# A change to a kernel

A Trainium2 kernel in raw Bass. Each change is traced through the code before it is run; then its result is given, and at the end why.

## The inputs

The reference program's inputs, by name, type and shape:

~~~text
x: float32 [50000, 96]
src: int32 [25000]
dst: int32 [25000]
edge_attr_4: float32 [25000, 4]
edge_attr_96: float32 [25000, 96]
L0_gnn_W_edge: float32 [96, 96]
L0_gnn_b_edge: float32 [96]
L0_gnn_eps: float32 []
L0_gnn_W1: float32 [96, 96]
L0_gnn_b1: float32 [96]
L0_gnn_W2: float32 [96, 96]
L0_gnn_b2: float32 [96]
L1_gnn_W_node: float32 [96, 96]
L1_gnn_b_node: float32 [96]
L1_gnn_g_node: float32 [96]
L1_gnn_beta_node: float32 [96]
L1_gnn_W_edge: float32 [4, 96]
L1_gnn_b_edge: float32 [96]
L1_gnn_g_edge: float32 [96]
L1_gnn_beta_edge: float32 [96]
L1_gnn_W_msg: float32 [288, 96]
L1_gnn_b_msg: float32 [96]
L1_gnn_g_msg: float32 [96]
L1_gnn_beta_msg: float32 [96]
~~~

## The kernel

This version passes the check below. Parts that the changes do not touch are left out, as marked.

~~~python
from contextlib import ExitStack
import concourse.bass as bass
from concourse import mybir
FP32 = mybir.dt.float32
BF16 = mybir.dt.bfloat16
INT32 = mybir.dt.int32
ALU = mybir.AluOpType
ACT = mybir.ActivationFunctionType
AX = mybir.AxisListType
P = 128
NODES, EDGES, C, CE = 50000, 25000, 96, 4
LN_EPS = BN_EPS = 1e-5
# ... lines 13 to 18 left out
TILES = NT + 1
# ... lines 20 to 29 left out
def done(g):
    return g + 1 + START
def ago(g, n):
    return g + 1 + START - n
def landed(turn):
    return 16 * (turn + 1)
def pairs_landed(g, pair=0):
    return 16 * (g * 2 + pair)
class Step:
    def __init__(self, it, pos, unroll, count=None):
        self.it, self.pos, self.unroll, self.count = it, pos, unroll, count
    def group(self, lag):
        return self.it * self.unroll + (self.pos - lag)
    def slot(self, lag, depth=2):
        return (self.pos - lag) % depth
    def turn(self, lag, depth=2):
        return self.it * (self.unroll // depth) + (self.pos - lag) // depth
    def live(self, lag):
        return self.count is None or 0 <= self.group(lag) < self.count
    def last(self, lag):
        return self.count is not None and self.group(lag) == self.count - 1
    def again(self, lag, n=2):
        return self.count is None or self.group(lag) >= n
def run_steps(eng, count, lag, step, unroll):
    first, last = lag // unroll + 1, count // unroll
    for t in range(first * unroll):
        step(Step(t // unroll, t % unroll, unroll, count))
# ... lines 57 to 59 left out
    for t in range(last * unroll, count + lag):
        step(Step(t // unroll, t % unroll, unroll, count))
def settle_waits(eng, mark):
    eng.sem_inc(mark, 1)
class Phase:
# ... lines 65 to 76 left out
    def sem(self, name):
        return self.stack.enter_context(self.nc.semaphore(f"{self.name}_{name}"))
    def sems(self, name, n=2):
        return [self.sem(f"{name}{i}") for i in range(n)]
    def count(self, name):
        s = self.sem(name)
        self.counts.append(s)
        return s
# ... lines 85 to 91 left out
def tiles(g, n=G):
    return span(g * G, n)
def per_tile(a):
    return a.rearrange("p (t o) -> p t o", o=1).broadcast_to([P, a.shape[1], C])
def edge_phase_0(nc, d, k):
    with Phase(nc, "e0") as ph:
# ... lines 98 to 104 left out
        S = ph.sb("same_dst", [P, 2, G, 2 * P])
# ... lines 106 to 115 left out
        rs = ph.sb("rstd", [P, 2, 3 * G])
# ... lines 117 to 127 left out
        gidx = ph.sb("gather_idx", [P, 4, G], INT32)
# ... lines 129 to 133 left out
        const_in, idx_in = ph.sem("const_in"), ph.sem("idx_in")
        zero_made, agg0_zeroed = ph.sem("zero_made"), ph.sem("agg0_zeroed")
        masks_made, masks_filled = ph.sem("masks_made"), ph.sem("masks_filled")
        rows_made, ones_made = ph.sem("rows_made"), ph.sem("ones_made")
        ea_in, ea4_in, dr_in, x_in = (ph.sems(n) for n in ("ea_in", "ea4_in", "dr_in", "x_in"))
        xs_in, scattered = ph.sems("xs_in", 4), ph.sems("scattered")
        gidx_made = ph.count("gidx_made")
        bn_made, halves_made, dif2_made, var_made = (ph.count(n) for n in ("bn_made", "halves_made", "dif2_made", "var_made"))
        std_made, rs_made, nb_made = ph.count("std_made"), ph.count("rs_made"), ph.count("nb_made")
        h_made, msg_made = ph.count("h_made"), ph.count("msg_made")
        S_made, earlier_made, dup_made = ph.count("S_made"), ph.count("earlier_made"), ph.count("dup_made")
        shift_made, srow_made, sidx_made = ph.count("shift_made"), ph.count("srow_made"), ph.count("sidx_made")
        pre_made, ef_made, tot_made = ph.count("pre_made"), ph.count("ef_made"), ph.count("tot_made")
        efr_made, efst_made, tot_out = ph.count("efr_made"), ph.count("efst_made"), ph.count("tot_out")
        pool_mark, dve_mark = ph.sem("pool_mark"), ph.sem("dve_mark")
# ... lines 149 to 153 left out
        with nc.Block() as block:
# ... lines 155 to 182 left out
                with sp.Fori(0, ZN) as i:
                    sp.dma_start(flat[:, bass.ds(i * ZW, ZW)], zero[:, :]).then_inc(agg0_zeroed, 16)
                sp.dma_start(flat[:, ZN * ZW:TILES * C1], zero[:, 0:TILES * C1 - ZN * ZW]).then_inc(agg0_zeroed, 16)
                for t in range(2, 4):
                    step(Step(0, t, 4, EG))
                with sp.Fori(1, EG // 4) as it:
                    for pos in range(4):
                        step(Step(it, pos, 4))
                for t in range(EG // 4 * 4, EG + 1):
                    step(Step(t // 4, t % 4, 4, EG))
            @block.gpsimd
            def _(pool):
                ph.prime(pool)
                pool.memset(zero[:, :], 0.0).then_inc(zero_made, 1)
                pool.memset(k.ident[:, :], 0.0).then_inc(masks_filled, 1)
                pool.memset(first[:, :, :], 1.0).then_inc(masks_filled, 1)
                pool.memset(msg[:, :, :, C:C1], 1.0).then_inc(ones_made, 1)
                pool.wait_ge(masks_filled, 2)
                pool.affine_select(out=k.ident[:, :], in_=k.ident[:, :], compare_op=ALU.not_equal, fill=1.0,
                                   base=0, pattern=[[-1, P]], channel_multiplier=1).then_inc(masks_made, 1)
                for u in range(2):
                    pool.affine_select(out=first[:, u, :], in_=first[:, u, :], compare_op=ALU.is_gt, fill=0.0,
                                       base=u * P, pattern=[[-1, 2 * P]], channel_multiplier=1).then_inc(masks_made, 1)
                for u in range(2):
                    pool.iota(dumpi[:, u:G:2], pattern=[[0, G // 2]], base=DUMP + u, channel_multiplier=TILES).then_inc(masks_made, 1)
                def gather(t, j):
                    s = t.slot(0, 4)
                    if j == 0:
                        pool.wait_ge(gidx_made, done(t.group(0)))
                        pool.wait_ge(h_made, ago(t.group(0), 4))
                        settle_waits(pool, pool_mark)
                    pool.indirect_dma_start(out=xs[:, s, j, :], out_offset=None, in_=xrows,
                                            in_offset=bass.IndirectOffsetOnAxis(ap=gidx[:, s, j:j + 1], axis=0)).then_inc(xs_in[s], 16)
                def scatter(t, j):
                    g = t.group(5)
                    if j == 0:
                        pool.wait_ge(tot_out, done(g))
                        pool.wait_ge(sidx_made, done(g))
                        if not t.again(5, 1):
                            pool.wait_ge(agg0_zeroed, 16 * (ZN + 1))
                    if j == 2 or j == 0 and t.again(5, 1):
                        for u in range(2):
                            pool.wait_ge(scattered[u], pairs_landed(g, j // 2))
                        settle_waits(pool, pool_mark)
                    pool.indirect_dma_start(out=aggrows, out_offset=bass.IndirectOffsetOnAxis(ap=sidx[:, t.slot(5), j:j + 1], axis=0),
                                            in_=tot[:, t.slot(5), j, :], in_offset=None, compute_op=ALU.add,
                                            bounds_check=P * TILES - 1, oob_is_err=True).then_inc(scattered[j % 2], 16)
                def step(t):
                    for half in range(2):
                        if t.live(5):
                            for j in (2 * half, 2 * half + 1):
                                scatter(t, j)
                        if t.live(0):
                            for j in (2 * half, 2 * half + 1):
                                gather(t, j)
                steps(pool, step)
                for u in range(2):
                    pool.wait_ge(scattered[u], pairs_landed(EG))
            @block.vector
            def _(dve):
                V = nc.vector
                V.memset(eaT[C:C1, :, :], 1.0).then_inc(ones_made, 1)
                dve.wait_ge(idx_in, 32)
                n = 0
                for of, to in ((srci, k.src_row), (dsti, k.dst_row)):
                    V.tensor_scalar(lo[:, :], of[:, :], P - 1, None, ALU.bitwise_and).then_inc(rows_made, 1)
                    V.tensor_scalar(hi[:, :], of[:, :], 7, None, ALU.logical_shift_right).then_inc(rows_made, 1)
                    dve.wait_ge(rows_made, n + 2)
                    V.scalar_tensor_tensor(to[:, :], lo[:, :], float(TILES), hi[:, :], ALU.mult, ALU.add).then_inc(rows_made, 1)
                    n += 3
                    dve.wait_ge(rows_made, n)
                V.tensor_copy(k.dst_f[:, :], dsti[:, :])
                dve.wait_ge(masks_made, 5)
                V.tensor_copy(dumpf[:, :], dumpi[:, :]).then_inc(rows_made, 1)
                dve.wait_ge(rows_made, n + 1)
                V.tensor_tensor(dump[:, :].rearrange("p (g j) -> p g j", j=G),
                                dumpf[:, :].rearrange("p (o j) -> p o j", o=1).broadcast_to([P, EG, G]),
                                k.dst_row[:, :].rearrange("p (g j) -> p g j", j=G), ALU.subtract).then_inc(rows_made, 1)
                dve.wait_ge(const_in, 16 * 12)
                V.tensor_scalar(k.one_eps[:, :], k.one_eps[:, :], 1.0, None, ALU.add)
# ... lines 263 to 268 stand in the diff
                        V.reciprocal(rs[:, s, :], sd[:, s, :]).then_inc(rs_made, 1)
                        dve.wait_ge(rs_made, done(g))
                        V.scalar_tensor_tensor(nb[:, s, :], mean2[:, s, 0:G], -0.5, rs[:, s, 0:G], ALU.mult, ALU.mult).then_inc(nb_made, 1)
                        V.tensor_scalar(k.mean[:, span(g * 2 * G, 2 * G)], mean2[:, s, G:3 * G], 0.5, None, ALU.mult)
                        V.tensor_scalar(k.rstd[:, span(g * 2 * G, 2 * G)], rs[:, s, G:3 * G], k.one_eps[:, :], None, ALU.mult)
                    if t.live(4):
                        g, s = t.group(4), t.slot(4)
                        dve.wait_ge(srow_made, done(g))
                        if t.again(4):
                            for u in range(2):
# ... lines 279 to 286 stand in the diff
                        dve.wait_ge(xs_in[t.slot(2, 4)], 16 * G * (t.turn(2, 4) + 1))
                        for j in range(G):
                            V.bn_stats(bn[:, s, j, :, :], xs[:, t.slot(2, 4), j, :])
                        for j in range(2 * G):
                            last = V.bn_stats(bn[:, s, G + j, :, :], k.R[:, span(g * 2 * G + j, 1), :])
                        last.then_inc(bn_made, 1)
                    if t.live(3):
                        g, s = t.group(3), t.slot(3)
                        dve.wait_ge(dr_in[s], landed(t.turn(3)))
                        dve.wait_ge(tot_made, ago(g, 2))
                        for j in range(G):
                            pair = dr[:, s, (j // 2) * 2 * P:(j // 2 + 1) * 2 * P]
                            last = V.tensor_scalar(S[:, s, j, :], pair, k.dst_f[:, span(g * G + j, 1)], None, ALU.is_equal)
                        last.then_inc(S_made, 1)
                    if t.live(2):
                        g, s = t.group(2), t.slot(2)
                        dve.wait_ge(bn_made, done(g))
                        V.tensor_tensor(mean2[:, s, :], bn[:, s, :, 0, 1], bn[:, s, :, 1, 1], ALU.add)
                        V.tensor_tensor(dif[:, s, :], bn[:, s, :, 0, 1], bn[:, s, :, 1, 1], ALU.subtract)
                        V.tensor_tensor(sq[:, s, :], bn[:, s, :, 0, 2], bn[:, s, :, 1, 2], ALU.add).then_inc(halves_made, 1)
                        dve.wait_ge(halves_made, done(g))
                        V.tensor_tensor(dif2[:, s, :], dif[:, s, :], dif[:, s, :], ALU.mult).then_inc(dif2_made, 1)
                        dve.wait_ge(dif2_made, done(g))
                        V.scalar_tensor_tensor(var4[:, s, :], sq[:, s, :], 4.0 / C, dif2[:, s, :], ALU.mult, ALU.add).then_inc(var_made, 1)
                    if t.live(3):
                        g, s = t.group(3), t.slot(3)
                        for j in range(G):
                            n = (j % 2 + 1) * P
                            at = (j // 2) * 2 * P
                            last = V.scalar_tensor_tensor(junk[:, j, 0:n], dr[:, s, at:at + n], k.dst_f[:, span(g * G + j, 1)],
                                                          first[:, j % 2, 0:n], ALU.is_equal, ALU.mult, accum_out=earlier[:, s, j:j + 1])
                        last.then_inc(earlier_made, 1)
                        dve.wait_ge(earlier_made, done(g))
                        V.tensor_scalar(dup[:, s, :], earlier[:, s, :], 0.0, None, ALU.is_gt).then_inc(dup_made, 1)
                        dve.wait_ge(efr_made, done(g))
                        V.bn_stats(k.ef_bn[:, span(g, 1), :], efT[:, s, 0:EW_LAST if t.last(3) else W]).then_inc(efst_made, 1)
                        dve.wait_ge(dup_made, done(g))
                        V.tensor_tensor(shift[:, s, :], dup[:, s, :], dump[:, tiles(g)], ALU.mult).then_inc(shift_made, 1)
                        dve.wait_ge(shift_made, done(g))
                        V.tensor_tensor(k.scatter_row[:, tiles(g)], shift[:, s, :], k.dst_row[:, tiles(g)], ALU.add).then_inc(srow_made, 1)
                steps(dve, step)
            @block.scalar
            def _(act):
                A = nc.scalar
                act.wait_ge(rows_made, 9)
                def step(t):
                    if t.live(3):
                        g, s = t.group(3), t.slot(3)
                        act.wait_ge(nb_made, done(g))
                        act.wait_ge(pre_made, ago(g, 2))
                        for j in range(G):
                            last = A.activation(h[:, s, j, :], xs[:, t.slot(3, 4), j, :], ACT.Relu, bias=nb[:, s, j:j + 1], scale=rs[:, s, j:j + 1])
                        last.then_inc(h_made, 1)
                    if t.live(4):
                        g, s = t.group(4), t.slot(4)
                        act.wait_ge(tot_made, done(g))
                        if t.again(4):
                            for u in range(2):
                                act.wait_ge(scattered[u], pairs_landed(g - 1))
                        A.copy(tot[:, s, :, :], ps_tot[s][:, :, :]).then_inc(tot_out, 1)
                    if t.live(3):
                        g, s = t.group(3), t.slot(3)
                        act.wait_ge(pre_made, done(g))
                        act.wait_ge(tot_made, ago(g, 2))
                        A.activation(msg[:, s, :, 0:C], ps_pre[s][:, :, :], ACT.Relu).then_inc(msg_made, 1)
                    if t.live(2):
                        g, s = t.group(2), t.slot(2)
                        act.wait_ge(var_made, done(g))
                        act.wait_ge(rs_made, ago(g, 2))
                        A.activation(sd[:, s, :], var4[:, s, :], ACT.Sqrt, bias=k.ln_eps[:, :], scale=0.25).then_inc(std_made, 1)
                        act.wait_ge(ef_made, done(g))
                        act.wait_ge(efst_made, ago(g, 2))
                        A.activation(efT[:, s, :], ps_ef[s][:, :], ACT.Relu, bias=k.b_ef[:, :]).then_inc(efr_made, 1)
                steps(act, step)
            @block.tensor
            def _(pe):
                T = nc.tensor
                pe.wait_ge(const_in, 16 * 12)
                pe.wait_ge(masks_made, 5)
                pe.wait_ge(ones_made, 2)
                def step(t):
                    if t.live(4):
                        g, s = t.group(4), t.slot(4)
                        pe.wait_ge(S_made, done(g))
                        pe.wait_ge(msg_made, done(g))
                        pe.wait_ge(tot_out, ago(g, 2))
                        for j in range(G):
                            for u in range(2):
                                i = j // 2 * 2 + u
                                last = T.matmul(ps_tot[s][:, j, :], S[:, s, i, (j % 2) * P:(j % 2 + 1) * P], msg[:, s, i, :],
                                                start=(u == 0), stop=(u == 1))
                        last.then_inc(tot_made, 1)
                    if t.live(2):
                        g, s = t.group(2), t.slot(2)
                        pe.wait_ge(ea4_in[s], landed(t.turn(2)))
                        pe.wait_ge(efr_made, ago(g, 2))
                        T.matmul(ps_ef[s][:, :], k.w_ef[:, :], ea4T[:, s, :], start=True, stop=True).then_inc(ef_made, 1)
                    if t.live(3):
                        g, s = t.group(3), t.slot(3)
                        pe.wait_ge(ea_in[s], landed(t.turn(3)))
                        pe.wait_ge(msg_made, ago(g, 2))
                        pe.wait_ge(h_made, done(g))
                        for j in range(G):
                            T.matmul(ps_pre[s][:, j, :], eaT[:, s, j * P:(j + 1) * P], k.w_e0[:, :], start=True, stop=False)
                            last = T.matmul(ps_pre[s][:, j, :], k.ident[:, :], h[:, s, j, :], start=False, stop=True)
                        last.then_inc(pre_made, 1)
                steps(pe, step)
def node_phase(nc, d, k):
    with Phase(nc, "n0") as ph:
        h0 = ph.sb("h0", [P, 2, G, C])
        agg = ph.sb("agg", [P, 4, G, C1])
        hhT = ph.sb("hhT", [UROWS, 2, W])
        r1T = ph.sb("r1T", [C1, 2, W])
        bn = ph.sb("bn", [P, 2, G, 6])
        mv = ph.sb("mean_var", [P, 2, G, 2])
        nm = ph.sb("less_mean", [P, 2, G])
        sd = ph.sb("std", [P, 2, G])
        rs = ph.sb("rstd", [P, 2, G])
        h1 = ph.sb("h1", [P, 4, G, C])
        zero = ph.sb("zero", [P, 2 * G, C])
        efmv = ph.sb("ef_mean_var", [C, 2])
        efsd = ph.sb("ef_std", [C, 1])
        efa = ph.sb("ef_scale", [C, 1])
        fold = ph.sb("ef_fold", [C, C1])
        ps_T = [ph.ps(f"T{s}", [C1, W]) for s in range(2)]
        ps_1 = [ph.ps(f"w1{s}", [C, W]) for s in range(2)]
        ps_2 = [ph.ps(f"w2{s}", [P, G, C]) for s in range(2)]
        ps_f = ph.ps("fold", [C1, C])
        setup = ph.sem("setup")
        std_ef, fold_made, zero_made, ones_made = (ph.sem(n) for n in ("std_ef", "fold_made", "zero_made", "ones_made"))
        agg_in, h1_out, rows_out = ph.sems("agg_in", 4), ph.sems("h1_out", 4), ph.sems("rows_out")
        agg1_zeroed = ph.sem("agg1_zeroed")
# ... lines 419 to 425 stand in the diff
            run_steps(eng, NG, LAG, step, 4)
        with nc.Block() as block:
            @block.sync
            def _(sp):
                sp.wait_ge(zero_made, 1)
                sp.dma_start(d["agg1"][:, NT:TILES, :], zero[:, 0:TILES - NT, :]).then_inc(agg1_zeroed, 16)
                sp.dma_start(d["h1"][:, NT:TILES, :], zero[:, 0:TILES - NT, :]).then_inc(agg1_zeroed, 16)
# ... lines 433 to 439 stand in the diff
                        sp.wait_ge(T_made, ago(g, 4))
                        sp.dma_start(agg[:, s, :, :], d["agg0"][:, tiles(g), :]).then_inc(agg_in[s], 16)
                        if t.pos % 2 == 0:
                            sp.dma_start(d["agg1"][:, tiles(g, 2 * G), :], zero[:, :, :]).then_inc(agg1_zeroed, 16)
                    if t.live(5):
                        g, s = t.group(5), t.slot(5)
                        sp.wait_ge(hhT_made, done(g))
                        sp.dma_start(d["uT"][DEGREE:UROWS, span(g * W, W)], hhT[DEGREE:UROWS, s, :]).then_inc(rows_out[s], 16)
                steps(sp, step)
                sp.wait_ge(agg1_zeroed, 16 * (NG // 2 + 2))
                for s in range(4):
                    sp.wait_ge(h1_out[s], landed(-(-(NG - s) // 4)))
                for s in range(2):
                    sp.wait_ge(rows_out[s], landed(NG // 2))
            @block.gpsimd
            def _(pool):
                ph.prime(pool)
                for out in h1_out + rows_out:
                    pool.sem_inc(out, 16)
                pool.memset(zero[:, :, :], 0.0).then_inc(zero_made, 1)
                def step(t):
                    if t.live(2):
                        g, s = t.group(2), t.slot(2, 4)
                        pool.wait_ge(h0_made, done(g))
                        pool.wait_ge(agg_in[s], landed(t.turn(2, 4)))
                        pool.tensor_tensor(agg[:, s, :, 0:C], h0[:, t.slot(2), :, :], agg[:, s, :, 0:C], ALU.add).then_inc(hh_made, 1)
                    if t.live(0):
# ... lines 467 to 472 stand in the diff
                A = nc.scalar
                act.wait_ge(setup, 1)
                A.activation(efsd[:, :], efmv[:, 1:2], ACT.Sqrt, bias=k.ln_eps[0:C, :]).then_inc(std_ef, 1)
                act.wait_ge(ones_made, 2)
                def step(t):
                    if t.live(9):
                        g, s = t.group(9), t.slot(9)
                        act.wait_ge(nm_made, done(g))
                        act.wait_ge(rs_made, ago(g, 2))
                        A.activation(sd[:, s, :], mv[:, s, :, 1], ACT.Sqrt, bias=k.ln_eps[:, :]).then_inc(std_made, 1)
                        act.wait_ge(h1_out[t.slot(9, 4)], landed(t.turn(9, 4)))
                        for j in range(G):
                            last = A.activation(h1[:, t.slot(9, 4), j, :], k.R[:, span(g * G + j, 1), :], ACT.Relu, bias=nm[:, s, j:j + 1])
                        last.then_inc(relu_made, 1)
                    if t.live(4):
                        g, s = t.group(4), t.slot(4)
                        act.wait_ge(T_made, done(g))
                        act.wait_ge(w1_made, ago(g, 2))
                        act.wait_ge(rows_out[s], landed(t.turn(4)))
                        A.copy(hhT[0:C1, s, :], ps_T[s][:, :]).then_inc(hhT_made, 1)
                    if t.live(6):
                        g, s = t.group(6), t.slot(6)
                        act.wait_ge(w1_made, done(g))
                        act.wait_ge(w2_made, ago(g, 2))
                        A.activation(r1T[0:C, s, :], ps_1[s][:, :], ACT.Relu, bias=k.b1[:, :]).then_inc(r1_made, 1)
                steps(act, step)
            @block.vector
            def _(dve):
                V = nc.vector
                V.memset(r1T[C:C1, :, :], 1.0).then_inc(ones_made, 1)
                V.memset(hhT[C:UROWS, :, :], 1.0).then_inc(ones_made, 1)
                V.bn_aggr(efmv[:, :], k.ef_bn[:, :, :]).then_inc(setup, 1)
                dve.wait_ge(std_ef, 1)
                V.reciprocal(efa[:, :], efsd[:, :]).then_inc(setup, 1)
                dve.wait_ge(setup, 2)
                V.tensor_tensor(efa[:, :], efa[:, :], k.bn_gb[:, 2:3], ALU.mult).then_inc(setup, 1)
                dve.wait_ge(setup, 3)
                V.tensor_scalar(fold[:, 0:C], k.ident[0:C, 0:C], efa[:, :], None, ALU.mult)
                V.tensor_tensor(fold[:, C:C1], efmv[:, 0:1], efa[:, :], ALU.mult).then_inc(setup, 1)
                dve.wait_ge(setup, 4)
                V.tensor_tensor(fold[:, C:C1], k.bn_gb[:, 3:4], fold[:, C:C1], ALU.subtract).then_inc(setup, 1)
                dve.wait_ge(fold_made, 1)
                V.tensor_copy(k.w_ef_msg[0:C, :], ps_f[0:C, :])
                V.tensor_tensor(k.w_ef_msg[C:C1, :], ps_f[C:C1, :], k.b_msg[C:C1, :], ALU.add)
                def step(t):
                    if t.live(8):
                        g, s = t.group(8), t.slot(8)
                        dve.wait_ge(w2_made, done(g))
                        V.tensor_tensor(k.R[:, tiles(g), :], ps_2[s][:, :, :], k.R[:, tiles(g), :], ALU.add).then_inc(x1_made, 1)
                    if t.live(1):
                        g, s = t.group(1), t.slot(1)
                        dve.wait_ge(less_made, done(g))
                        V.scalar_tensor_tensor(h0[:, s, :, :], h0[:, s, :, :], 0.0, per_tile(k.rstd[:, tiles(g)]), ALU.max, ALU.mult).then_inc(h0_made, 1)
                    if t.live(8):
                        g, s = t.group(8), t.slot(8)
                        dve.wait_ge(x1_made, done(g))
                        settle_waits(dve, dve_mark)
                        for j in range(G):
                            last = V.bn_stats(bn[:, s, j, :], k.R[:, span(g * G + j, 1), :])
                        last.then_inc(bn_made, 1)
# ... lines 533 to 538 stand in the diff
                        dve.wait_ge(bn_made, done(g))
                        dve.wait_ge(relu_made, ago(g, 2))
                        settle_waits(dve, dve_mark)
# ... lines 542 to 552 stand in the diff
                        V.tensor_scalar(nm[:, s, :], mv[:, s, :, 0], -1.0, None, ALU.mult).then_inc(nm_made, 1)
                steps(dve, step)
            @block.tensor
            def _(pe):
                T = nc.tensor
                pe.wait_ge(setup, 5)
                T.matmul(ps_f[:, :], fold[:, :], k.w_msg[:, 2, :], start=True, stop=True).then_inc(fold_made, 1)
                pe.wait_ge(ones_made, 2)
                def step(t):
                    if t.live(7):
                        g, s = t.group(7), t.slot(7)
                        pe.wait_ge(r1_made, done(g))
                        pe.wait_ge(x1_made, ago(g, 2))
                        for j in range(G):
                            last = T.matmul(ps_2[s][:, j, :], r1T[:, s, j * P:(j + 1) * P], k.w2[:, :], start=True, stop=True)
                        last.then_inc(w2_made, 1)
                    if t.live(3):
                        g, s = t.group(3), t.slot(3)
                        pe.wait_ge(hh_made, done(g))
                        pe.wait_ge(hhT_made, ago(g, 2))
                        for j in range(G):
                            last = T.transpose(ps_T[s][:, j * P:(j + 1) * P], agg[:, t.slot(3, 4), j, :], k.ident[:, :])
                        last.then_inc(T_made, 1)
                    if t.live(5):
                        g, s = t.group(5), t.slot(5)
                        pe.wait_ge(hhT_made, done(g))
                        pe.wait_ge(r1_made, ago(g, 2))
                        T.matmul(ps_1[s][:, :], k.w1[:, :], hhT[0:C, s, :], start=True, stop=True).then_inc(w1_made, 1)
                steps(pe, step)
def edge_phase_1(nc, d, k):
    with Phase(nc, "e1") as ph:
        hs = ph.sb("h_src", [P, 4, G, C])
        hd = ph.sb("h_dst", [P, 4, G, C])
        ea4T = ph.sb("ea4T", [CE, 2, W])
        dr = ph.sb("dst_row", [P, 2, W], INT32)
        hsT = ph.sb("h_srcT", [C, W])
        hdT = ph.sb("h_dstT", [C, W])
        efT = ph.sb("efT", [C1, W])
        msg = ph.sb("msg", [P, 2, G, C1])
        S = ph.sb("same_dst", [P, 2, G, 2 * P])
        tot = ph.sb("tot", [P, 2, G, C])
        gidx = ph.sb("gather_idx", [P, 4, 2, G], INT32)
        sidx = ph.sb("scatter_idx", [P, 2, G], INT32)
        h1 = ph.sb("h1", [P, 2, G, C])
        h1T = ph.sb("h1T", [C, 2, W])
        uT = ph.sb("uT", [C, 2, W])
        nothing = ph.sb("nothing", [P, C1])
        ps_s = ph.ps("sT", [C, W])
        ps_d = ph.ps("dT", [C, W])
        ps_ef = ph.ps("ef", [C, W])
        ps_m = ph.ps("m", [P, G, C])
        ps_tot = ph.ps("tot", [P, G, C])
        ps_hT = ph.ps("hT", [C, W])
        ps_u = ph.ps("u", [C, W])
        ps_gram = ph.ps("gram", [C, C1])
        ones_made, nothing_made = ph.sem("ones_made"), ph.sem("nothing_made")
        ea4_in, dr_in, scattered = (ph.sems(n) for n in ("ea4_in", "dr_in", "scattered"))
        hs_in, hd_in = ph.sems("hs_in", 4), ph.sems("hd_in", 4)
        h1_in, uT_out = ph.sems("h1_in"), ph.sems("uT_out")
        gidx_made, sidx_made, S_made, sT_out, dT_out = (ph.count(n) for n in ("gidx_made", "sidx_made", "S_made", "sT_out", "dT_out"))
        s_made, d_made, ef_made, ef_out = (ph.count(n) for n in ("s_made", "d_made", "ef_made", "ef_out"))
        m_made, msg_made, tot_made, tot_out = (ph.count(n) for n in ("m_made", "msg_made", "tot_made", "tot_out"))
        hT_made, hT_out, u_made, uT_made, ubn_made = (ph.count(n) for n in ("hT_made", "hT_out", "u_made", "uT_made", "ubn_made"))
        gram_made = ph.sem("gram_made")
        pool_mark, dve_mark = ph.sem("pool_mark"), ph.sem("dve_mark")
        hrows = d["h1"].rearrange("p t c -> (p t) c")
        aggrows = d["agg1"].rearrange("p t c -> (p t) c")
        LAG = 4
        def steps(eng, step):
            run_steps(eng, EG, LAG, step, 4)
        with nc.Block() as block:
            @block.sync
            def _(sp):
                def step(t):
                    if t.live(2):
                        for v in range(2):
                            u = t.group(2) * 2 + v
                            sp.wait_ge(uT_made, done(u))
                            sp.dma_start(d["uT"][0:C, span(u * W, W)], uT[:, v, :]).then_inc(uT_out[v], 16)
                    if t.live(0):
                        g, s = t.group(0), t.slot(0)
                        for v in range(2):
                            u = g * 2 + v
                            sp.wait_ge(hT_made, ago(u, 2))
                            sp.dma_start(h1[:, v, :, :], d["h1"][:, tiles(u), :]).then_inc(h1_in[v], 16)
# ... lines 638 to 645 left out
            def _(pool):
# ... lines 647 to 651 left out
                def gather(t, j):
                    g, s = t.group(0), t.slot(0, 4)
                    if j == 0:
                        pool.wait_ge(gidx_made, done(g))
# ... lines 656 to 658 left out
                    for v, (to, got) in enumerate(((hs, hs_in), (hd, hd_in))):
                        pool.indirect_dma_start(out=to[:, s, j, :], out_offset=None, in_=hrows,
                                                in_offset=bass.IndirectOffsetOnAxis(ap=gidx[:, s, v, j:j + 1], axis=0)).then_inc(got[s], 16)
                def scatter(t, j):
# ... lines 663 to 666 left out
                    if j == 2 or j == 0 and t.again(4, 1):
# ... lines 668 to 685 left out
            def _(dve):
                V = nc.vector
                V.memset(efT[C:C1, :], 1.0).then_inc(ones_made, 1)
                def indices(t):
                    g, s = t.group(0), t.slot(0, 4)
                    if t.again(0, 4):
                        dve.wait_ge(hs_in[s], 16 * G * t.turn(0, 4))
                        dve.wait_ge(hd_in[s], 16 * G * t.turn(0, 4))
                        settle_waits(dve, dve_mark)
                    V.tensor_copy(gidx[:, s, 0, :], k.src_row[:, tiles(g)])
                    V.tensor_copy(gidx[:, s, 1, :], k.dst_row[:, tiles(g)]).then_inc(gidx_made, 1)
                def step(t):
# ... lines 698 to 710 left out
                    if t.live(2):
                        dve.wait_ge(dr_in[s], landed(t.turn(2)))
# ... lines 713 to 717 left out
                    if t.live(3):
                        g, s = t.group(3), t.slot(3)
                        if t.again(3):
# ... lines 721 to 723 left out
                        V.tensor_copy(sidx[:, s, :], k.scatter_row[:, tiles(g)]).then_inc(sidx_made, 1)
# ... lines 725 to 734 left out
            def _(act):
                A = nc.scalar
                def step(t):
# ... lines 738 to 749 left out
                    if t.live(3):
                        g, s = t.group(3), t.slot(3)
                        act.wait_ge(tot_made, done(g))
                        if t.again(3):
# ... lines 754 to 765 left out
            def _(pe):
# ... lines 767 to 774 left out
                def node_T(t, v):
# ... lines 776 to 778 left out
                    transposes(ps_hT, h1, v, hT_made)
# ... lines 780 to 784 left out
                def step(t):
# ... lines 786 to 795 left out
                    if t.live(2):
                        g, s = t.group(2), t.slot(2, 4)
                        pe.wait_ge(hs_in[s], 16 * G * (t.turn(2, 4) + 1))
                        pe.wait_ge(sT_out, ago(g, 1))
                        transposes(ps_s, hs, s, s_made)
                        pe.wait_ge(hd_in[s], 16 * G * (t.turn(2, 4) + 1))
                        pe.wait_ge(dT_out, ago(g, 1))
                        transposes(ps_d, hd, s, d_made)
                        pe.wait_ge(ea4_in[t.slot(2)], landed(t.turn(2)))
# ... lines 805 to 829 left out
def final_phase(nc, d, k):
    with Phase(nc, "f") as ph:
# ... lines 832 to 846 left out
        setup, std_made, fold_made = (ph.sem(n) for n in ("setup", "std_made", "fold_made"))
        agg_in, uT_in, y_out = ph.sems("agg_in", 4), ph.sems("uT_in", 4), ph.sems("y_out", 4)
        scaled, ps_made, sum_made, y_made = (ph.count(n) for n in ("scaled", "ps_made", "sum_made", "y_made"))
        pool_mark, dve_mark = ph.sem("pool_mark"), ph.sem("dve_mark")
# ... lines 851 to 854 left out
        with nc.Block() as block:
            @block.sync
            def _(sp):
                def step(t):
                    if t.live(0):
                        g, s = t.group(0), t.slot(0, 4)
                        sp.wait_ge(y_made, ago(g, 4))
                        sp.dma_start(agg[:, s, :, :], d["agg1"][:, tiles(g), :]).then_inc(agg_in[s], 16)
# ... lines 863 to 878 left out
            def _(dve):
# ... lines 880 to 887 left out
                V.tensor_scalar(st[:, 1, 0:1], k.gram[:, C:C1], 1.0 / EDGES, None, ALU.mult)
                settle(V.tensor_tensor(tmp[:, :], k.gram[:, 0:C], k.ident[0:C, 0:C], ALU.mult))
                settle(V.reduce_sum(st[:, 1, 1:2], tmp[:, :], AX.X))
                settle(V.tensor_tensor(sd[:, 1:2], st[:, 1, 0:1], st[:, 1, 0:1], ALU.mult))
                settle(V.scalar_tensor_tensor(st[:, 1, 1:2], st[:, 1, 1:2], 1.0 / EDGES, sd[:, 1:2], ALU.mult, ALU.subtract))
                dve.wait_ge(std_made, 1)
                settle(V.reciprocal(scale[:, :], sd[:, :]))
                settle(V.tensor_tensor(scale[:, :], scale[:, :], k.bn_gb[:, 0:5:4], ALU.mult))
                settle(V.tensor_tensor(shift[:, :], st[:, :, 0], scale[:, :], ALU.mult))
                settle(V.tensor_tensor(shift[:, :], k.bn_gb[:, 1:6:4], shift[:, :], ALU.subtract))
                V.tensor_scalar(fold[:, 0:C], k.ident[0:C, 0:C], scale[:, 0:1], None, ALU.mult)
# ... lines 899 to 906 left out
                def step(t):
                    if t.live(3):
                        g, s = t.group(3), t.slot(3, 4)
                        dve.wait_ge(ps_made, done(g))
                        dve.wait_ge(y_out[s], landed(t.turn(3, 4)))
                        V.tensor_tensor(y[:, s, :, :], ps_y[t.slot(3)][:, :, :], k.R[:, tiles(g), :], ALU.add).then_inc(sum_made, 1)
                    if t.live(2):
                        g, s = t.group(2), t.slot(2, 4)
                        dve.wait_ge(agg_in[s], landed(t.turn(2, 4)))
                        V.tensor_tensor(agg[:, s, :, :], agg[:, s, :, :], a_rows, ALU.mult).then_inc(scaled, 1)
                steps(dve, step)
            @block.scalar
            def _(act):
                A = nc.scalar
                act.wait_ge(setup, 4)
                A.activation(sd[:, :], st[:, :, 1], ACT.Sqrt, bias=k.ln_eps[0:C, :]).then_inc(std_made, 1)
                def step(t):
                    if t.live(5):
                        g, s = t.group(5), t.slot(5, 4)
                        act.wait_ge(y_made, done(g))
                        act.dma_start(d["out"][:, tiles(g), :], y[:, s, :, :]).then_inc(y_out[s], 16)
# ... lines 928 to 931 left out
            def _(pe):
# ... lines 933 to 937 left out
                def step(t):
                    if t.live(2):
                        g, s = t.group(2), t.slot(2, 4)
                        pe.wait_ge(uT_in[s], landed(t.turn(2, 4)))
# ... lines 942 to 946 left out
def gnn_kernel(nc, d):
    with Phase(nc, "all") as ph:
# ... lines 949 to 952 left out
        k.src_row = ph.sb("src_row", [P, ET], INT32)
# ... lines 954 to 978 left out
def kernel(x, src, dst, edge_attr_4, edge_attr_96, L0_gnn_W_edge, L0_gnn_b_edge, L0_gnn_eps, L0_gnn_W1, L0_gnn_b1,
# ... lines 980 to 1020 left out
    d["h1"] = nc.dram_tensor("h1", (P, TILES, C), FP32, kind="Internal").ap()
# ... lines 1022 to 1026 left out
~~~

## The check

Each version is built for the chip and then run in the instruction-level simulator with its race detector on. The run must end, and the outputs must be finite and agree with the reference within bounds. A version can fail by a data race, a semaphore race, a deadlock, NaN or inf, wrong values, a read of memory that it has not written, or a refusal by the build. The simulator fills memory that was never written with NaN and refuses most reads of bytes that still belong to an earlier tile.

## Change 1, to the kernel above

~~~diff
--- before.py
+++ after.py
@@ -263,6 +263,8 @@
                 V.memset(k.ln_eps[:, :], LN_EPS).then_inc(rows_made, 1)
                 dve.wait_ge(rows_made, n + 3)
                 def step(t):
+                    if t.live(0):
+                        V.tensor_copy(gidx[:, t.slot(0, 4), :], k.src_row[:, tiles(t.group(0))]).then_inc(gidx_made, 1)
                     if t.live(3):
                         g, s = t.group(3), t.slot(3)
                         dve.wait_ge(std_made, done(g))
@@ -279,8 +281,6 @@
                                 dve.wait_ge(scattered[u], pairs_landed(g - 1))
                         settle_waits(dve, dve_mark)
                         V.tensor_copy(sidx[:, s, :], k.scatter_row[:, tiles(g)]).then_inc(sidx_made, 1)
-                    if t.live(0):
-                        V.tensor_copy(gidx[:, t.slot(0, 4), :], k.src_row[:, tiles(t.group(0))]).then_inc(gidx_made, 1)
                     if t.live(2):
                         g, s = t.group(2), t.slot(2)
                         dve.wait_ge(x_in[s], landed(t.turn(2)))
@@ -419,7 +419,8 @@
         less_made, h0_made, hh_made = ph.count("less_made"), ph.count("h0_made"), ph.count("hh_made")
         T_made, hhT_made, w1_made, r1_made = (ph.count(n) for n in ("T_made", "hhT_made", "w1_made", "r1_made"))
         w2_made, x1_made, bn_made, mv_made = (ph.count(n) for n in ("w2_made", "x1_made", "bn_made", "mv_made"))
-        nm_made, std_made, relu_made, rs_made, h1_made = (ph.count(n) for n in ("nm_made", "std_made", "relu_made", "rs_made", "h1_made"))
+        nm_made, std_made, relu_made, rs_made = (ph.count(n) for n in ("nm_made", "std_made", "relu_made", "rs_made"))
+        h1_made = [ph.sem(f"h1_made{s}") for s in range(2)]
         pool_mark, dve_mark, act_mark = ph.sem("pool_mark"), ph.sem("dve_mark"), ph.sem("act_mark")
         LAG = 11
         def steps(eng, step):
@@ -433,7 +434,7 @@
                 def step(t):
                     if t.live(11):
                         g, s = t.group(11), t.slot(11, 4)
-                        sp.wait_ge(h1_made, done(g))
+                        sp.wait_ge(h1_made[t.slot(11)], t.turn(11) + 1)
                         sp.dma_start(d["h1"][:, tiles(g), :], h1[:, s, :, :]).then_inc(h1_out[s], 16)
                     if t.live(0):
                         g, s = t.group(0), t.slot(0, 4)
@@ -467,6 +468,11 @@
                         g, s = t.group(0), t.slot(0)
                         pool.wait_ge(hh_made, ago(g, 2))
                         pool.tensor_tensor(h0[:, s, :, :], k.R[:, tiles(g), :], per_tile(k.mean[:, tiles(g)]), ALU.subtract).then_inc(less_made, 1)
+                    if t.live(10) and not t.slot(10):
+                        g, s = t.group(10), t.slot(10)
+                        pool.wait_ge(relu_made, done(g))
+                        pool.wait_ge(rs_made, done(g))
+                        pool.tensor_tensor(h1[:, t.slot(10, 4), :, :], h1[:, t.slot(10, 4), :, :], per_tile(rs[:, s, :]), ALU.mult).then_inc(h1_made[s], 1)
                 steps(pool, step)
             @block.scalar
             def _(act):
@@ -533,6 +539,8 @@
                     if t.live(10):
                         g, s = t.group(10), t.slot(10)
                         dve.wait_ge(std_made, done(g))
+                        if t.again(10):
+                            dve.wait_ge(h1_made[s], t.turn(10))
                         V.reciprocal(rs[:, s, :], sd[:, s, :]).then_inc(rs_made, 1)
                     if t.live(8):
                         g, s = t.group(8), t.slot(8)
@@ -542,11 +550,11 @@
                         for j in range(G):
                             last = V.bn_aggr(mv[:, s, j, :], bn[:, s, j, :])
                         last.then_inc(mv_made, 1)
-                    if t.live(10):
+                    if t.live(10) and t.slot(10):
                         g, s = t.group(10), t.slot(10)
                         dve.wait_ge(relu_made, done(g))
                         dve.wait_ge(rs_made, done(g))
-                        V.tensor_tensor(h1[:, t.slot(10, 4), :, :], h1[:, t.slot(10, 4), :, :], per_tile(rs[:, s, :]), ALU.mult).then_inc(h1_made, 1)
+                        V.tensor_tensor(h1[:, t.slot(10, 4), :, :], h1[:, t.slot(10, 4), :, :], per_tile(rs[:, s, :]), ALU.mult).then_inc(h1_made[s], 1)
                     if t.live(8):
                         g, s = t.group(8), t.slot(8)
                         dve.wait_ge(mv_made, done(g))
~~~

### Trace

1. The hunks in order.
   - e0, DVE step: the copy of `k.src_row` into `gidx[:, slot4, :]` with `gidx_made` moves from after the `sidx` copy to the top of the step.
   - n0, semaphores: `h1_made` leaves the `ph.count` family and becomes two `ph.sem` semaphores.
   - n0, SP: the h1 store waits on `h1_made[t.slot(11)]` for `t.turn(11) + 1`.
   - n0, Pool: a new multiply of `h1` by `rs` for even groups.
   - n0, DVE: an extra wait before the reciprocal into `rs`; the multiply is limited to odd groups and increments `h1_made[s]`.

2. Does the earlier `gidx` write overtake the gathers that read that slot? At step t the copy writes slot t%4, last read by the gathers of group t-4. DVE waits `xs_in[t.slot(2, 4)]` for `16 * G * (t.turn(2, 4) + 1)` in its group(2) block, so group t-4 was awaited in step t-2. For t=4, slot 0: step 2 awaited group 0, all G gathers of 16 each. For t=20, step 18 awaited group 16. The gathers share one semaphore, and the total is the full sum, so none is pending. The next gather on that slot is held by `gidx_made`, which this copy raises, so later increments cannot fill the count. The last live copy is at the last edge group and has the same distance. Closed by the `xs_in` wait.

3. Does an earlier `gidx_made` let Pool overwrite `xs` too soon? `gather` also waits `h_made, ago(t.group(0), 4)`: h of group g-4 is made. The ACT read of `xs` is that instruction itself. The DVE `bn_stats` read lies behind `bn_made`, `var_made`, `std_made`, `rs_made` and `nb_made`, which h waits for. Closed. At the first step `dve.wait_ge(rows_made, n + 3)` stands before the copy, with n=6, so `src_row` exists. The neighbours of the copy are the `srow_made` tensor_tensor of the step before and the reciprocal after `std_made`; neither touches `gidx`.

4. Did the old place supply an order through the `scattered` waits that Pool now lacks? Pool scatters group t-5 after waiting on `tot_out`, `sidx_made` and the earlier `scattered` totals itself. The DVE wait `pairs_landed(g - 1)` with g=t-4 is 32(t-5), and Pool issues group t-5 only after waiting for that same total. The counts remain ordered, and the waits before the `sidx` copy are unchanged.

5. Index arithmetic of the new semaphores. SP at step 11 (it=2, pos=3): group 0, slot (-8)%2=0, turn 4+(-4)=0, wait 1. At step 12 (it=3, pos=0): group 1, slot (-11)%2=1, turn 6+(-6)=0, wait 1. At step 53 (it=13, pos=1): group 42, slot 0, turn 26-5=21, wait 22; even groups 0 to 42 are 22 multiplies. So group = 2*turn + slot and the wait matches. Without priming, the value starts at the plain semaphore's zero, as `agg_in` assumes; the count matches because no START is in the new waits. The lines of `Phase` that clear or prime are left out, but the printed unprimed semaphores of this phase are waited from zero in the same way.

6. Who increments each one? Pool runs under `not t.slot(10)`, DVE under `t.slot(10)`; both test a Python integer. So `h1_made[0]` has only Pool and `h1_made[1]` only DVE as its source. Was any old user of `h1_made` with START left over? The printed node phase has only the SP wait, which was changed. No wait can be met by different increments.

7. New Pool multiply: does it read finished data? `h1[:, t.slot(10, 4)]` is written by ACT, whose last activation raises `relu_made`; Pool waits `relu_made, done(g)`. The Trainium skill (TensorE page) states that ACT is strict FIFO, so the last of the G activations closes the earlier ones. `rs` is written by the DVE reciprocal with `rs_made`, waited for with `done(g)`. All operands are in SBUF, so the rule that GpSimd cannot touch PSUM is kept. `per_tile(rs[:, s, :])` has shape [P, G, C], like h1. Its neighbour on Pool writes `h0`, reading `k.R` and `k.mean`; it shares no bytes with h1 or rs, and the operands of both start at partition 0, so each Q7 core keeps to the same partitions in both, and the lack of a barrier between Q7 cores is harmless for this pair.

8. Can `rs` be overwritten while Pool still reads it? DVE writes `rs[:, s]` for group g; Pool reads it for g-2 when g is even. The new wait is `h1_made[s] >= t.turn(10)` under `t.again(10)`. Groups 0 and 1 (steps 10 and 11, still unrolled) skip it. In `run_steps`, first = 11//4+1 = 3, so the loop starts at step 12: group 2, turn 6-5=1, wait 1, which is the multiply of group 0. At step 52 (it=13, pos=0): group 42, turn 26-5=21, wait 21, and even groups 0 to 40 are 21. In the tail, turn still equals the number of earlier groups of that slot. For odd slots it waits for DVE's own multiply of g-2. Closed.

9. Can `h1` be overwritten by ACT? The activation for group g+4 waits `h1_out[t.slot(9, 4)]` for `landed(t.turn(9, 4))`. With the prime of 16, this requires the store of group g, and that store waits for `h1_made` of group g. Pool's multiply is behind it. Closed.

10. What did the removed even-group DVE waits protect? `relu_made, done(t-10)` stood ahead of the write of `nm[:, s]` for group t-8, whose slot ACT reads as bias for group t-10. The block for group(8) just above waits `relu_made, ago(g, 2)` with g=t-8, the very same value, ahead of `bn_aggr` into `mv`. So `nm` and `mv` remain guarded. `sd` is guarded by ACT's `rs_made, ago(g, 2)`, since the reciprocal reads `sd` before raising it.

11. Can Pool's new waits close a cycle? Pool step t needs relu of t-10 (ACT step t-1) and rs of t-10 (DVE step t). DVE step t needs `less_made` of t-1 (Pool step t-1), `w2_made` of t-8 (PE step t-1), `std_made` of t-10 (ACT step t-1) and `h1_made` of t-12 (step t-2). ACT step t needs `nm_made` of t-9 (DVE t-1), `h1_out` for t-13 (SP t-2) and `T_made` of t-4 (PE t-1). PE step t needs `hh_made` of t-3 (Pool t-1). SP needs h1 of t-11 (t-1). Every edge goes to an earlier step except Pool t to DVE t, and nothing in DVE t returns to Pool t. The Pool block is also last in its step. No cycle.

12. The end of the phase. With two node groups per edge group, the node count is even. The last even and odd groups each get their multiply within the lag of 11, and SP's final `h1_out` waits cover every store, which themselves follow every multiply. One semaphore more than before leaves this phase far below the 256 on the core, of which some are reserved. There is no growth in SBUF or PSUM.

13. Values: Pool computes the same fp32 product as DVE did, in place, once per group; even and odd conditions are complementary, so no group is scaled twice or left unscaled.

14. Weighing. No fault was found in any place. The riskiest access is the reciprocal's overwrite of `rs[:, 0, :]` against Pool's read two groups earlier, closed by `dve.wait_ge(h1_made[s], t.turn(10))`. The moved `gidx` write is closed by the `xs_in` wait two steps before. What remains uncertain is only the omitted lines of `Phase`. The forecast is that the version passes.

Verdict before the run: it passes the check (chance of passing: 93 in 100).

### Result

The version passed the check.

## Why change 1 passed

A near version failed with a data race:

~~~text
RaceCondition: Single-core race (core 0)
WRITE(n0_rstd) without proper synchronization with prior op READ(n0_rstd) which is Pool instruction #647, but this WRITE is only synchronized with Pool instructions through #645.
Prior Instruction I-3134 :  PL TensorTensor wait:S[n0_rs_made]>=93 out=[dt.float32@n0_h1_set:[[1536, 128], [1, 384]]] in=[dt.float32@n0_h1_set:[[1536, 128], [1, 384]], dt.float32@n0_rstd_set:[[8, 128], [1, 4], [0, 96]]] op=AluOpType.mult  update:S[n0_h1_made0]++1
Current Instruction I-4094 : DVE Reciprocal wait:S[n0_std_made]>=95 out=[dt.float32@n0_rstd_set:[[8, 128], [1, 4]]] in=[dt.float32@n0_std_set:[[8, 128], [1, 4]]]  update:S[n0_rs_made]++1
~~~

From that version to this one:

~~~diff
--- before.py
+++ after.py
@@ -540,4 +540,6 @@
                         g, s = t.group(10), t.slot(10)
                         dve.wait_ge(std_made, done(g))
+                        if t.again(10):
+                            dve.wait_ge(h1_made[s], t.turn(10))
                         V.reciprocal(rs[:, s, :], sd[:, s, :]).then_inc(rs_made, 1)
                     if t.live(8):
~~~

The easiest place to break is the reuse of `rs`. The multiply for even groups now runs on Pool, while DVE writes the same slot again two groups later with `V.reciprocal(rs[:, s, :], sd[:, s, :])`. DVE's program order does not separate that read, on Pool, from that write. The line that does is `dve.wait_ge(h1_made[s], t.turn(10))`: even groups 0 to g-2 give exactly `t.turn(10)` increments, all from Pool.

The near version lacks only that wait and its guard. Its message names the pair: Pool #647, reading `n0_rstd` and raising `n0_h1_made0`, against the DVE Reciprocal. The waits 93 and 95 put them two groups apart, in one slot. The message supplies the rule: the write must be synchronized with that read.

The late report is likely explained by `less_made`. DVE's wait for it in step t is met by Pool's subtract of step t-1, which follows Pool's multiply of step t-2; this hides the gap until the subtracts under `t.live(0)` end. START and NG are left out; with START 4 and NG 98, the pair is groups 88 and 90, and #645 is the last subtract.

The Trainium skill (GPSIMD page) lets whatever waits on an instruction's semaphore rely on its completion. The chip was not run.

The trace in hindsight. The forecast was right. Step 8 decided it: groups 0 and 1 skip the wait, group 2 waits for 1, and group 42 waits for 21, the count of even groups 0 to 40. These recount correctly. Step 10 rightly finds `relu_made, ago(g, 2)` at g=t-8 equal to `done(t-10)`.

Step 11 is false in "Every edge goes to an earlier step except Pool t to DVE t": same-engine waits inside one step exist, such as Pool's `hh_made, ago(g, 2)`, raised earlier in that Pool step. Program order makes them harmless.

Step 5 rested on the left-out lines of `Phase` for the zero start of `h1_made`, and step 12 on an unprinted node count. The pass leaves no failure from either in the simulator.

To carry over. When a multiply moves from the engine that rewrites its operand to another engine, check that the rewrite waits for the moved read of that slot, and check the last steps too, where another stage's waits may have stopped covering it.
